# A change to a kernel

A Trainium2 kernel in Tile. Each change is traced through the code before it is run; then its result is given, and at the end why.

## The inputs

From the reference program:

~~~python
kernel_name = 'mk_adj_preln_d2_adj_128_7406d0'
~~~

The reference program's inputs, by name, type and shape:

~~~text
x: float32 [16, 1024, 128]
adj: float32 [16, 1024, 1024]
nodemask: int32 [16, 1024]
L0_gnn_Wq: float32 [128, 128]
L0_gnn_bq: float32 [128]
L0_gnn_Wk: float32 [128, 128]
L0_gnn_bk: float32 [128]
L0_gnn_Wv: float32 [128, 128]
L0_gnn_bv: float32 [128]
L0_gnn_Wo: float32 [128, 128]
L0_gnn_bo: float32 [128]
L1_gnn_Wr1: float32 [128, 128]
L1_gnn_Wx1: float32 [128, 128]
L1_gnn_b1: float32 [128]
L1_gnn_g1: float32 [128]
L1_gnn_be1: float32 [128]
L1_gnn_Wr2: float32 [128, 128]
L1_gnn_Wx2: float32 [128, 128]
L1_gnn_b2: float32 [128]
L1_gnn_g2: float32 [128]
L1_gnn_be2: float32 [128]
L1_gnn_Wr3: float32 [128, 128]
L1_gnn_Wx3: float32 [128, 128]
L1_gnn_b3: float32 [128]
L1_gnn_g3: float32 [128]
L1_gnn_be3: float32 [128]
L1_gnn_Wl: float32 [384, 128]
L1_gnn_bl: float32 [128]
~~~

## The kernel

This version passes the check below. Parts that the changes do not touch are left out, as marked.

~~~python
import math
from contextlib import ExitStack
import concourse.bass as bass
import concourse.tile as tile
from concourse import mybir
from concourse.masks import make_identity, make_upper_triangular
from concourse._compat import with_exitstack
F32 = mybir.dt.float32
BF = mybir.dt.bfloat16
F16 = mybir.dt.float16
U8 = mybir.dt.uint8
I32 = mybir.dt.int32
# ... lines 13 to 15 left out
PSUM = bass.MemoryType.PSUM
DRAM = bass.MemoryType.DRAM
P = 128
# ... lines 19 to 22 left out
ROUNDS = 7
# ... lines 24 to 26 left out
def swept(ctx: ExitStack, tc: tile.TileContext, t: dict, out: bass.AP, flag: bass.AP):
    nc = tc.nc
    x, adj, nodemask = t["x"], t["adj"], t["nodemask"]
    B, N, D = x.shape
    H = 8
    HD = D // H
    NB = N // P
    HB = NB // 2
    HN = N // 2
    const = ctx.enter_context(tc.tile_pool(name="const", bufs=1))
# ... lines 37 to 40 left out
    adjT_d = [[dram.tile([P, NB, HN], F32, name=f"adjT_d{b}_{c}") for c in range(2)] for b in range(B)]
    ident = const.tile([P, P], F32, name="ident")
    make_identity(nc, ident)
    ident_bf = const.tile([P, P], BF, name="ident_bf")
# ... lines 45 to 58 left out
    mr_d = [dram.tile([P, NB, N], BF, name=f"mr_d{b}") for b in range(B)]
    kill = const.tile([P, B, NB], F32, name="kill")
    mf = const.tile([P, B * NB], F32, name="mf")
    with ExitStack() as p1:
        pool = p1.enter_context(tc.tile_pool(name="p1", bufs=2))
        one = p1.enter_context(tc.tile_pool(name="p1one", bufs=1))
        small = p1.enter_context(tc.tile_pool(name="p1small", bufs=4))
        ps_s = p1.enter_context(tc.tile_pool(name="ps_s", bufs=2, space=PSUM))
        ps_o = p1.enter_context(tc.tile_pool(name="ps_o", bufs=1, space=PSUM))
        ps_m = p1.enter_context(tc.tile_pool(name="ps_m", bufs=1, space=PSUM))
        ps_d = p1.enter_context(tc.tile_pool(name="ps_d", bufs=1, space=PSUM))
        nr_i = small.tile([B * NB, P], I32, name="nr_i", bufs=1)
        nc.sync.dma_start(nr_i, nodemask.rearrange("b (k p) -> (b k) p", p=P))
        nr_f = small.tile([B * NB, P], F32, name="nr_f", tag="raw", bufs=1)
        nc.vector.tensor_copy(nr_f, nr_i)
        mps = ps_m.tile([P, 512], F32, name="mps", tag="m")
        nc.tensor.transpose(mps[:, : B * NB], nr_f, ident[: B * NB, : B * NB])
        nc.vector.tensor_copy(mf, mps[:, : B * NB])
        nc.vector.tensor_scalar(
            kill.rearrange("p b k -> p (b k)"), mf, 0.0, -1e5, ALU.is_equal, ALU.mult
        )
        wts = {}
        for name in ("Wq", "Wk", "Wv", "Wo"):
            raw = small.tile([P, D], F32, name=f"raw_{name}", tag="raw", bufs=1)
            nc.sync.dma_start(raw, t[f"L0_gnn_{name}"])
            wps = ps_m.tile([P, 512], F32, name=f"wps_{name}", tag="m")
            nc.tensor.transpose(wps[:, :D], raw, ident)
            wts[name] = one.tile([P, D], F32, name=name)
            nc.vector.tensor_copy(wts[name], wps[:, :D])
        bk = one.tile([P, 1], F32, name="bk")
        nc.sync.dma_start(bk, t["L0_gnn_bk"].rearrange("(d o) -> d o", o=1))
        own = one.tile([P, 2], F32, name="own")
        nc.vector.tensor_reduce(
            own,
            ident.rearrange("p (j g d) -> p g j d", g=2, d=HD),
            AX.XY,
            ALU.add,
        )
        bq = one.tile([P, 3], F32, name="bq")
        nc.sync.dma_start(bq[:, 2:3], t["L0_gnn_bq"].rearrange("(d o) -> d o", o=1))
        nc.vector.tensor_tensor(bq[:, 0:2], own, bq[:, 2:3].to_broadcast([P, 2]), ALU.mult)
        v1s = [one.tile([P, NB, H, 32], F32, name=f"v1_{i}") for i in range(2)]
        for v1 in v1s:
            nc.gpsimd.memset(v1, 0.0)
            nc.gpsimd.memset(v1[:, :, :, HD : HD + 1], 1.0)
        never = one.tile([P, P], BF, name="never")
        nc.vector.tensor_scalar(never, ident, -BIG, None, ALU.mult)
        signs = one.tile([P, NB, 2, B], F32, name="signs")
        zeros = one.tile([P, B * 2 * NB], F32, name="zeros")
        eps8 = one.tile([P, 32], F32, name="eps8")
        nc.vector.memset(eps8, 0.0)
        nc.vector.memset(eps8[:, HD : HD + 1], 1e-8)
        rden = one.tile([P, B * 2, HB, H], F32, name="rden")
        def layer_norm_relu(dst, src, name):
            st = small.tile([P, 3, NB], F32, name=f"st_{name}", tag="lnst", bufs=2)
            nc.vector.tensor_reduce(st[:, 0, :], src, AX.X, ALU.add)
            nc.vector.tensor_scalar(st[:, 0, :], st[:, 0, :], 1.0 / D, None, ALU.mult)
# ... lines 116 to 162 stand in the diff
                    nc.tensor.matmul(pv[:, i, :], hT[:, n : n + P], wts["Wv"], start=True, stop=True)
                for i in range(HB):
                    nc.vector.tensor_tensor(
                        v1[:, c * HB + i, :, :HD],
                        pv[:, i, :].rearrange("p (h d) -> p h d", d=HD),
# ... lines 168 to 184 stand in the diff
                        on[:, i, :, :].rearrange("p h d -> p (h d)"), oTs[g][:, i * P : (i + 1) * P], ident
                    )
                rd = rden[:, 2 * b + c, :, 4 * g : 4 * g + 4]
                nc.vector.reciprocal(rd.unsqueeze(3), on[:, :, :, HD : HD + 1])
                for i in range(HB):
# ... lines 190 to 196 stand in the diff
                    pc[:, i * P : (i + 1) * P], cx[:, i, :, :].rearrange("p h d -> p (h d)"), ident
# ... lines 198 to 224 stand in the diff
            late = None
            def values(acc, v1, m, g, es, ws):
                for j in range(4):
                    nc.tensor.matmul(
                        acc[32 * j : 32 * j + 32, g, :], v1[:, m, 2 * j + g, :],
                        ws[j // 2][:, j % 2, :], start=(m == 0), stop=False,
                    )
                for j in range(4):
                    nc.tensor.matmul(
                        acc[32 * j : 32 * j + 32, g, :], eps8,
                        es[j // 2][:, j % 2, :], start=False, stop=(m == NB - 1),
                    )
            turns = [(b, c, m) for b in range(B) for c in range(2) for m in range(NB)]
            tiles = {}
            def load(i):
                if i >= len(turns):
                    return
                b, c, m = turns[i]
                a = pool.tile([P, HB, P], F32, name=f"a_{b}_{c}_{m}", tag="a", bufs=3)
                nc.sync.dma_start(
                    a, adj[b, c * HN : (c + 1) * HN, m * P : (m + 1) * P].rearrange("(k p) m -> p k m", p=P)
                )
                tiles[i] = a
            def turn_over(i):
                if i >= len(turns):
                    return
                b, c, m = turns[i]
                a = tiles.pop(i)
                pa = ps_m.tile([P, 512], F32, name=f"pa_{b}_{c}_{m}", tag="m")
                for k in range(HB):
                    nc.tensor.transpose(pa[:, k * P : (k + 1) * P], a[:, k, :], ident)
# ... lines 256 to 262 stand in the diff
            turn_over(0)
            for i, (b, c, m) in enumerate(turns):
                mm = slice(m * P, (m + 1) * P)
                if m == 0:
# ... lines 267 to 274 stand in the diff
                    scs = [
                        ps_s.tile([P, 2, HN], F32, name=f"sc_{b}_{c}_{m}_{g}_{q}", tag="sc")
                        for q in range(2)
                    ]
                    for j in range(4):
                        nc.tensor.matmul(scs[j // 2][:, j % 2, :], never, nomask, start=True, stop=False)
                    for j in range(4):
                        rows = slice(32 * j, 32 * j + 32)
                        nc.tensor.matmul(
# ... lines 284 to 289 stand in the diff
                    for q in range(2):
                        e = pool.tile([P, 2, HN], F32, name=f"e_{b}_{c}_{m}_{g}_{q}", tag="e", bufs=4)
                        nc.scalar.activation(e, scs[q], AF.Exp, scale=1.0 / math.sqrt(HD))
                        es.append(e)
                    for q in range(2):
                        w = pool.tile([P, 2, HN], F32, name=f"w_{b}_{c}_{m}_{g}_{q}", tag="w", bufs=4)
                        nc.vector.tensor_tensor(w, es[q], aT.to_broadcast([P, 2, HN]), ALU.mult)
# ... lines 297 to 312 stand in the diff
        make_upper_triangular(nc, beyond, 1.0, diag=False)
        one_bf = one.tile([P, 1], BF, name="one_bf")
        nc.vector.memset(one_bf, 1.0)
        changed = one.tile([P, NB * B], F32, name="changed")
        MAGIC = 1.5 * 2.0**23
        def each(ap):
            return ap.unsqueeze(1).to_broadcast([P, B, P])
        def dilation():
            for k in range(NB):
                n0 = k * P
                n1 = n0 + P
                rk = one.tile([P, B, N + 2], BF, name=f"rk_{k}", tag="rk")
                nc.gpsimd.memset(rk[:, :, 0:2], 0)
                left = small.tile([P, B], F32, name=f"left_{k}", tag="left", bufs=2)
                right = signs[:, k, 1, :]
                if k == 0:
                    nc.vector.memset(left, 0.0)
# ... lines 330 to 342 stand in the diff
                        )
                        if n1 < N:
# ... lines 345 to 352 stand in the diff
                        )
                    yield 0.2 + 0.001 * n0, False
                dg = rk[:, :, 2 + n0 : 2 + n1]
                up = one.tile([P, B, P], BF, name=f"up_{k}", tag="up")
                go_on = one.tile([P, B, P], BF, name=f"go_on_{k}", tag="valid")
                nc.gpsimd.memset(go_on, 1.0)
                nc.gpsimd.memset(go_on[:, :, 0:1], 0.0)
                yield 0.0, True
                nc.vector.tensor_tensor(up, dg, each(upto), ALU.mult)
                w = one.tile([P, B, P], F16, name=f"w_{k}", tag="wd")
                nc.vector.tensor_tensor_scan(
                    w.rearrange("p b i -> p (b i)"),
                    go_on.rearrange("p b i -> p (b i)"),
                    up.rearrange("p b i -> p (b i)"),
                    0.0, ALU.mult, ALU.add,
                )
                yield 6.0, True
                valid = one.tile([P, B, P], BF, name=f"valid_{k}", tag="valid")
                pds = []
                for c in range(2):
                    pd = ps_d.tile([P, B // 2, P], BF, name=f"pd_{k}_{c}", tag="d")
                    for b in range(B // 2):
                        nc.tensor.transpose(pd[:, b, :], dg[:, c * B // 2 + b, :], ident_bf)
                    hb = slice(c * B // 2, (c + 1) * B // 2)
                    yield 0.0, True
                    nc.vector.tensor_tensor(valid[:, hb, :], pd, up[:, hb, :], ALU.mult)
                cs = small.tile([P, 6, B], F32, name=f"cs_{k}", tag="cs", bufs=2)
                total, most, half, onw, last1, prev = (cs[:, i, :] for i in range(6))
                nc.vector.tensor_copy(onw, w[:, :, P - 1])
                nc.vector.tensor_reduce(last1, dg, AX.X, ALU.add)
                nc.vector.tensor_tensor(total, left, right, ALU.add)
                nc.vector.tensor_tensor(total, total, last1, ALU.add)
                nc.vector.tensor_tensor(most, total, kill[:, :, k], ALU.add)
                nc.vector.tensor_tensor(onw, onw, right, ALU.add)
                nc.vector.scalar_tensor_tensor(half, total, -0.5, onw, ALU.mult, ALU.add)
                nc.vector.tensor_scalar(half, half, 0.25, None, ALU.add)
                nc.vector.tensor_scalar(last1, onw, 1024.0, None, ALU.add)
                yield 4.5, True
                nc.vector.tensor_tensor(valid, valid, each(beyond), ALU.mult)
                nc.vector.scalar_tensor_tensor(
                    w.rearrange("p b i -> p (b i)"), w.rearrange("p b i -> p (b i)"), 1024.0,
                    valid.rearrange("p b i -> p (b i)"), ALU.add, ALU.mult,
                )
                yield 3.5, True
                final = one.tile([P, B, P], BF, name=f"final_{k}", tag="up")
                nc.vector.tensor_tensor(
                    final, w, last1.unsqueeze(2).to_broadcast([P, B, P]), ALU.is_equal
                )
                yield 3.8, True
                hit = one.tile([P, B, P], BF, name=f"hit_{k}", tag="hit")
                gone = vb = None
                full = {2, ROUNDS - 1} if k < 5 else {0, 2, 4, ROUNDS - 1} if k == 5 else set(range(ROUNDS))
                rare = small.tile([P, B], F32, name=f"rare_{k}", tag="rare", bufs=2)
                nc.vector.memset(rare, 0.0)
                for r in range(ROUNDS):
                    v = small.tile([P, 6, B], F32, name=f"v_{k}_{r}", tag="v", bufs=2)
                    num, y, c, high, at, lost = (v[:, i, :] for i in range(6))
                    if gone is None:
# ... lines 411 to 418 left out
                    if r == ROUNDS - 1:
# ... lines 420 to 422 left out
                    nc.vector.scalar_tensor_tensor(at, high, -4096.0, c, ALU.mult, ALU.add)
                    nc.vector.tensor_scalar(at, at, 4096.0, None, ALU.add)
                    for b in range(B):
                        nc.vector.tensor_scalar(
                            hit[:, b, :], w[:, b, :], at[:, b : b + 1], None, ALU.is_equal
                        )
                    if r in full:
                        vb = small.tile([P, 2, B], BF, name=f"vb_{k}_{r}", tag="vb", bufs=2)
                        nc.vector.scalar_tensor_tensor(vb[:, 0, :], num, 1.5, high, ALU.is_gt, ALU.subtract)
                        nc.vector.scalar_tensor_tensor(c, y, 1024.0, c, ALU.add, ALU.is_gt)
                        nc.vector.tensor_tensor(vb[:, 1, :], c, high, ALU.mult)
                    yield 3.3, True
                    gone = ps_d.tile([P, 512], F32, name=f"gone_{k}_{r}", tag="d")
                    for b in range(B):
                        nc.tensor.matmul(gone[:, b : b + 1], hit[:, b, :], one_bf, start=True, stop=True)
                    if r in full:
                        for b in range(B):
                            g = gone[:, B + b : B + b + 1]
                            nc.tensor.matmul(g, valid[:, b, :], vb[:, 0, b : b + 1], start=True, stop=False)
                            nc.tensor.matmul(g, final[:, b, :], vb[:, 1, b : b + 1], start=False, stop=True)
                    yield 0.0, True
                th = small.tile([P, 4, B], F32, name=f"th_{k}", tag="th", bufs=2)
                num, mid_at, off, allof = (th[:, i, :] for i in range(4))
                high, lost = v[:, 3, :], v[:, 5, :]
                nc.vector.tensor_copy(rare, gone[:, B : 2 * B])
                nc.vector.tensor_tensor(lost, rare, gone[:, :B], ALU.add)
                nc.vector.tensor_tensor(changed[:, k * B : (k + 1) * B], lost, prev, ALU.not_equal)
                nc.vector.tensor_tensor(num, most, lost, ALU.subtract)
                nc.vector.tensor_scalar(high, num, 10.5, None, ALU.is_gt)
                nc.vector.scalar_tensor_tensor(allof, num, 1.5, high, ALU.is_gt, ALU.subtract)
                nc.vector.tensor_scalar(num, num, 0.5, 0.25, ALU.mult, ALU.add)
                nc.vector.tensor_scalar(num, num, MAGIC, MAGIC, ALU.add, ALU.subtract)
                nc.vector.tensor_scalar(mid_at, num, -3.0, 1024.0, ALU.mult, ALU.add)
                nc.vector.scalar_tensor_tensor(off, num, 1.0, high, ALU.add, ALU.mult)
                nc.vector.tensor_scalar(off, off, -1.0, None, ALU.add)
                vf = small.tile([P, 2, B], F32, name=f"vf_{k}", tag="vf", bufs=1)
                nc.vector.tensor_copy(vf, vb)
                pd = None
                for c in range(5):
                    dvs = []
                    if c < 4:
                        for b in range(4 * c, 4 * c + 4):
                            dv = small.tile([P, 2, P], BF, name=f"dv_{k}_{b}", tag="dv", bufs=4)
                            for q in range(2):
                                nc.vector.tensor_scalar(
                                    dv[:, q, :], ident_bf, vf[:, q, b : b + 1], None, ALU.mult
                                )
                            dvs.append(dv)
                    yield 1.5, True
                    if c < 4:
                        pd = ps_d.tile([P, 4, P], F32, name=f"pr_{k}_{c}", tag="d")
                        for i in range(4):
                            b = 4 * c + i
                            nc.tensor.matmul(pd[:, i, :], hit[:, b, :], ident_bf, start=True, stop=False)
                            nc.tensor.matmul(pd[:, i, :], valid[:, b, :], dvs[i][:, 0, :], start=False, stop=False)
                            nc.tensor.matmul(pd[:, i, :], final[:, b, :], dvs[i][:, 1, :], start=False, stop=True)
                        yield 0.0, True
# ... lines 480 to 487 stand in the diff
                        nc.vector.tensor_tensor_scan(
                            wrs[b], rk[:, b, 1 : N + 1], rk[:, b, 2:], -1023.0, ALU.add, ALU.add
                        )
# ... lines 491 to 518 stand in the diff
                        nc.sync.dma_start(mr_d[b][:, k, :n1], er[:, :n1])
                        if k > 0:
                            nc.sync.dma_start(mr_d[b][:, :k, n0:n1], et[:, :k, :])
                        if k + 1 < NB:
# ... lines 523 to 529 stand in the diff
            with tc.manual_schedule(
                engines={mybir.EngineType.PE, mybir.EngineType.Activation, mybir.EngineType.DVE}
            ):
                for i, _ in enumerate(attention()):
                    while spent < total * (i + 8) / n_att:
                        step = next(todo, None)
                        if step is None:
                            spent = total
                            break
                        spent += step[0]
                        if step[1]:
                            break
                for _ in todo:
                    pass
        beside_attention()
        still = small.tile([P, 3], F32, name="still", bufs=1)
        nc.vector.tensor_reduce(still[:, 0:1], changed, AX.X, ALU.add)
        rd = rden.rearrange("p a i h -> p (a i h)")
        fits = pool.tile([P, B * NB * H], F32, name="fits", tag="s")
        nc.vector.tensor_scalar(fits, rd, 1e25, None, ALU.is_le)
        nc.vector.scalar_tensor_tensor(
            fits, rd, 1e-30, fits, ALU.is_ge, ALU.mult, accum_out=still[:, 1:2]
        )
        nc.vector.tensor_scalar(still[:, 1:2], still[:, 1:2], -1.0, float(B * NB * H), ALU.mult, ALU.add)
        nc.vector.tensor_tensor(still[:, 0:1], still[:, 0:1], still[:, 1:2], ALU.add)
        nc.vector.tensor_reduce(still[:, 1:2], signs, AX.XYZ, ALU.add)
        nc.vector.tensor_reduce(still[:, 2:3], zeros, AX.X, ALU.add)
        nc.vector.tensor_tensor(still[:, 1:2], still[:, 1:2], still[:, 2:3], ALU.add)
        nc.vector.tensor_scalar(still[:, 1:2], still[:, 1:2], -float(B * NB * N), None, ALU.add)
        pf = ps_m.tile([P, 512], F32, name="pf", tag="m")
        nc.tensor.matmul(pf[:, :2], ones, still[:, 0:2], start=True, stop=True)
        bad = small.tile([1, 2], F32, name="bad", bufs=1)
        nc.vector.tensor_scalar(bad, pf[:1, :2], 0.0, None, ALU.not_equal)
        nc.vector.tensor_tensor(flag, bad[:, 0:1], bad[:, 1:2], ALU.max)
    const = ctx.enter_context(tc.tile_pool(name="const2", bufs=1))
    wts = {}
    for name in ("Wr1", "Wx1", "Wr2", "Wx2", "Wr3", "Wx3"):
        wts[name] = const.tile([P, D], F32, name=name)
        nc.sync.dma_start(wts[name], t[f"L1_gnn_{name}"])
    wl = const.tile([P, 3, D], F32, name="wl")
    nc.sync.dma_start(wl, t["L1_gnn_Wl"].rearrange("(i p) d -> p i d", p=P))
    vec = {n: bcast_vec(const, f"L1_gnn_{n}") for i in "123" for n in (f"b{i}", f"g{i}", f"be{i}")}
    bl_bc = bcast_vec(const, "L1_gnn_bl")
    bn_eps = const.tile([P, 1], F32, name="bn_eps")
    nc.vector.memset(bn_eps, BN_EPS)
    deg = const.tile([P, B * NB], F32, name="deg")
    rdeg = const.tile([P, B * NB], F32, name="rdeg")
    mf2 = const.tile([P, B * NB], F32, name="mf2")
    nc.vector.tensor_tensor(mf2, mf, mf, ALU.mult)
    pool = ctx.enter_context(tc.tile_pool(name="p2", bufs=2))
    small = ctx.enter_context(tc.tile_pool(name="p2small", bufs=3))
    ps = ctx.enter_context(tc.tile_pool(name="p2ps", bufs=1, space=PSUM))
    mh = ctx.enter_context(tc.tile_pool(name="mh", bufs=1))
    hs = [None] * B
    def dilated(b, c):
        aT = pool.tile([P, NB, HN], F32, name=f"aT0_{b}_{c}", tag="aT", bufs=3)
        for i in range(c * HB, (c + 1) * HB):
            ad = pool.tile([P, N], F32, name=f"adj_{b}_{i}", tag="ad", bufs=3)
            nc.sync.dma_start(ad, adj[b, i * P : (i + 1) * P, :])
            at = b * NB + i
            mr = pool.tile([P, N], BF, name=f"mr_{b}_{i}", tag="mr", bufs=3)
            nc.sync.dma_start(mr, mr_d[b][:, i, :])
            nc.vector.scalar_tensor_tensor(
                ad, mr, 0.0, ad, ALU.is_equal, ALU.mult, accum_out=deg[:, at : at + 1]
# ... lines 594 to 598 left out
            nc.scalar.copy(aT[:, :, ii : ii + P], pt)
        nc.sync.dma_start(adjT_d[b][c], aT)
        return aT
    def transposed(h, name):
        hT = pool.tile([P, N], F32, name=f"hT_{name}", tag="hT")
        for c in range(2):
# ... lines 605 to 607 left out
            nc.scalar.copy(hT[:, c * HN : (c + 1) * HN], pt[:, :HN])
        return hT
    def output_part(L, b, hT):
        prev = pool.tile([P, NB, D], F32, name=f"acc_{L}_{b}", tag="acc")
        nc.sync.dma_start(prev, x1_d[b] if L == 0 else acc_d[L - 1][b])
        cols = slice(b * NB, (b + 1) * NB)
# ... lines 614 to 617 left out
        for c in range(2):
            py = ps.tile([P, HB, D], F32, name=f"py_{L}_{b}_{c}", tag="y")
            for i in range(HB):
                n = (c * HB + i) * P
                nc.tensor.matmul(py[:, i, :], hT[:, n : n + P], wl[:, L, :], start=True, stop=True)
# ... lines 623 to 637 left out
    for L in range(3):
        wr, wx, bias = wts[f"Wr{L + 1}"], wts[f"Wx{L + 1}"], vec[f"b{L + 1}"]
        psum_m = ps.tile([P, HB * D], F32, name=f"psum_m{L}", tag="stat")
        for b in range(B):
            cols = slice(b * NB, (b + 1) * NB)
# ... lines 643 to 649 left out
            else:
                aTs = []
                for c in range(2):
                    aT = pool.tile([P, NB, HN], F32, name=f"aT_{L}_{b}_{c}", tag="aT", bufs=3)
                    nc.sync.dma_start(aT, adjT_d[b][c])
                    aTs.append(aT)
                h = normalised(L - 1, b, gr)
            hT = transposed(h, f"{L}_{b}")
            if L > 0:
                output_part(L - 1, b, hT)
            gT = pool.tile([P, N], F32, name=f"gT_{L}_{b}", tag="gT")
            for c in range(2):
                pg = ps.tile([P, 512], F32, name=f"pg_{L}_{b}_{c}", tag="g")
                for j in range(NB):
                    nc.tensor.matmul(
                        pg[:, :HN], h[:, j, :], aTs[c][:, j, :], start=(j == 0), stop=(j == NB - 1)
                    )
                nc.scalar.copy(gT[:, c * HN : (c + 1) * HN], pg[:, :HN])
            if L == 0:
                hs[b] = mh.tile([P, NB, D], F32, name=f"hs{b}")
            for c in range(2):
                pa = ps.tile([P, HB, D], F32, name=f"pa_{L}_{b}_{c}", tag="a")
                pb = ps.tile([P, HB, D], F32, name=f"pb_{L}_{b}_{c}", tag="b")
                for i in range(HB):
                    n = (c * HB + i) * P
                    nc.tensor.matmul(pa[:, i, :], gT[:, n : n + P], wr, start=True, stop=True)
                    nc.tensor.matmul(pb[:, i, :], hT[:, n : n + P], wx, start=True, stop=True)
                k0 = b * NB + c * HB
                o = pool.tile([P, HB, D], F32, name=f"o_{L}_{b}_{c}", tag="o")
                nc.vector.tensor_tensor(o, pa, last(rdeg[:, k0 : k0 + HB], D), ALU.mult)
                nc.vector.tensor_tensor(o, o, pb, ALU.add)
                nc.gpsimd.tensor_tensor(o, o, mid(bias, HB), ALU.add)
# ... lines 682 to 691 left out
                nc.scalar.activation(hn, o, AF.Relu)
# ... lines 693 to 717 left out
        nc.scalar.activation(gr, gr, AF.Sqrt, bias=bn_eps, scale=1.0 / (B * N))
# ... lines 719 to 724 left out
def walked(ctx: ExitStack, tc: tile.TileContext, t: dict, out: bass.AP):
    nc = tc.nc
    x, adj, nodemask = t["x"], t["adj"], t["nodemask"]
    B, N, D = x.shape
    H = 8
    HD = D // H
    NB = N // P
    HB = NB // 2
    HN = N // 2
    NTRI = tri(NB)
    const = ctx.enter_context(tc.tile_pool(name="g_const", bufs=1))
# ... lines 736 to 739 left out
    adjT_d = [[dram.tile([P, NB, HN], F32, name=f"adjT_d{b}_{c}") for c in range(2)] for b in range(B)]
    ident = const.tile([P, P], F32, name="ident")
    make_identity(nc, ident)
    ident_bf = const.tile([P, P], BF, name="ident_bf")
# ... lines 744 to 759 left out
    kill = const.tile([B, N], BF, name="kill")
    mf = const.tile([P, B * NB], F32, name="mf")
    with ExitStack() as p1:
        pool = p1.enter_context(tc.tile_pool(name="g_p1", bufs=2))
        one = p1.enter_context(tc.tile_pool(name="g_p1one", bufs=1))
# ... lines 765 to 768 left out
        ps_m = p1.enter_context(tc.tile_pool(name="g_ps_m", bufs=1, space=PSUM))
# ... lines 770 to 779 left out
        wts = {}
        for name in ("Wq", "Wk", "Wv", "Wo"):
# ... lines 782 to 785 left out
            wts[name] = one.tile([P, D], F32, name=name)
            nc.vector.tensor_copy(wts[name], wps[:, :D])
# ... lines 788 to 798 left out
        def layer_norm_relu(dst, src, name):
# ... lines 800 to 806 left out
            nc.scalar.activation(st[:, 2, :], st[:, 1, :], AF.Sqrt, bias=ln_eps, scale=1.0 / D)
# ... lines 808 to 811 left out
        def attention():
            for b in range(B):
                xt = pool.tile([P, NB, D], F32, name=f"xt_{b}", tag="xin")
# ... lines 815 to 818 left out
                hT = pool.tile([P, N], F32, name=f"hT_{b}", tag="nomask")
                for c in range(2):
# ... lines 821 to 823 left out
                    nc.scalar.copy(hT[:, c * HN : (c + 1) * HN], pt[:, :HN])
                yield
                qT = one.tile([P, N], F32, name=f"qT_{b}", tag="qT")
                kT = one.tile([P, N], F32, name=f"kT_{b}", tag="kT")
                for dst, w, v in ((qT, wts["Wq"], bq), (kT, wts["Wk"], bk)):
                    for c in range(2):
                        pq = ps_m.tile([P, 512], F32, name=f"pq_{b}_{c}", tag="m")
                        nc.tensor.matmul(
                            pq[:, :HN], w, hT[:, c * HN : (c + 1) * HN], start=True, stop=True
                        )
                        nc.scalar.activation(
                            dst[:, c * HN : (c + 1) * HN], pq[:, :HN], AF.Identity, bias=v
                        )
                yield
                for c in range(2):
                    pv = ps_m.tile([P, 512], F32, name=f"pv_{b}_{c}", tag="m")
                    for i in range(HB):
                        n = (c * HB + i) * P
                        nc.tensor.matmul(
                            pv[:, i * D : (i + 1) * D], hT[:, n : n + P], wts["Wv"], start=True, stop=True
# ... lines 844 to 851 left out
                yield
                for k in range(NB):
                    at = pool.tile([P, N], F32, name=f"at_{b}_{k}", tag="at")
                    nc.sync.dma_start(at, adj[b, k * P : (k + 1) * P, :])
                    nomask = pool.tile([P, N], F32, name=f"nomask_{b}_{k}", tag="nomask")
                    nc.vector.tensor_scalar(nomask, at, 0.0, -BIG, ALU.is_equal, ALU.mult)
                    zs = small.tile([P, H], F32, name=f"zs_{b}_{k}", tag="zs")
                    qm = pool.tile([P, H, P], F32, name=f"qm_{b}_{k}", tag="qm")
                    nc.gpsimd.tensor_tensor(
                        qm, mid(qT[:, k * P : (k + 1) * P], H), last(own, P), ALU.mult
                    )
                    po = ps_o.tile([P, 2, P], F32, name=f"po_{b}_{k}", tag="po")
                    for hh in range(H):
                        g, r = hh // 4, 32 * (hh % 4)
                        sc = ps_s.tile([P, N], F32, name=f"sc_{b}_{k}_{hh}", tag="sc")
                        for c in range(2):
                            nc.tensor.matmul(
                                sc[:, c * HN : (c + 1) * HN],
                                qm[:, hh, :],
                                kT[:, c * HN : (c + 1) * HN],
# ... lines 872 to 876 left out
                        nc.vector.tensor_tensor_reduce(
                            s, sc, nomask, -1.0 / math.sqrt(HD), 3e38, ALU.add, ALU.min, mn
                        )
                        nc.scalar.activation(
                            s, s, AF.Exp, bias=mn, scale=-1.0, accum_out=zs[:, hh : hh + 1]
                        )
                        nc.gpsimd.tensor_tensor(s, s, at, ALU.mult)
# ... lines 884 to 887 left out
                        nc.scalar.copy(wT, pt)
# ... lines 889 to 892 left out
                        yield
                    oT = small.tile([P, 2, P], F32, name=f"oT_{b}_{k}", tag="oT", bufs=2)
                    nc.scalar.copy(oT, po)
# ... lines 896 to 912 left out
                    nc.scalar.copy(cxT, pc[:, :P])
                    pr = ps_m.tile([P, 512], F32, name=f"pr_{b}_{k}", tag="m")
                    nc.tensor.matmul(pr[:, :D], cxT, wts["Wo"], start=True, stop=True)
# ... lines 916 to 920 left out
                yield
        def dilation():
            dg = one.tile([B, P, P + 2], U8, name="dg")
            nc.vector.memset(dg, 0)
            for k in range(NB):
                n0 = k * P
                n1 = n0 + P
                rk = one.tile([P, B, N + 1], U8, name=f"rk_{k}", tag="rk")
# ... lines 929 to 931 left out
                low = slice(tri(k) * P, tri(k) * P + n0)
                for b in range(B):
                    ad = pool.tile([P, N], F32, name=f"ad_{k}_{b}", tag="rows", bufs=3)
                    nc.sync.dma_start(ad, adj[b, n0:n1, :])
                    if k > 0:
                        nc.vector.scalar_tensor_tensor(
                            rk[:, b, 1 : 1 + n0], ad[:, :n0], 0.0, mtri[b][:, low],
                            ALU.is_gt, ALU.is_gt, accum_out=cnt[:, 0, b : b + 1],
# ... lines 940 to 943 left out
                    if n1 < N:
                        nc.vector.tensor_scalar(
                            rk[:, b, 1 + n1 :], ad[:, n1:], 0.0, None, ALU.is_gt, ALU.add,
                            accum_out=cnt[:, 1, b : b + 1],
                        )
                    nc.sync.dma_start(dg[b : b + 1, :, 1 : 1 + P], rk[:, b, 1 + n0 : 1 + n1])
                    yield
# ... lines 951 to 960 left out
                for n in range(P):
# ... lines 962 to 985 left out
                    yield
# ... lines 987 to 993 left out
                for b in range(B):
# ... lines 995 to 1004 left out
                    er = pool.tile([P, N], BF, name=f"er_{k}_{b}", tag="er")
                    eh = er[:, n0:]
# ... lines 1007 to 1009 left out
                    pe = ps_m.tile([P, NB, P], BF, name=f"pe_{k}_{b}", tag="m")
                    for j in range(k, NB):
                        nc.tensor.transpose(pe[:, j, :], er[:, j * P : (j + 1) * P], ident_bf)
                    diag = mtri[b][:, (tri(k) + k) * P : (tri(k) + k + 1) * P]
                    nc.vector.tensor_tensor(diag, pe[:, k, :], er[:, n0:n1], ALU.max)
                    for j in range(k + 1, NB):
                        nc.scalar.copy(mtri[b][:, (tri(j) + k) * P : (tri(j) + k + 1) * P], pe[:, j, :])
                    yield
# ... lines 1018 to 1020 left out
        done = 0
        for i, _ in enumerate(attention()):
            while done * n_att < (i + 1) * n_dil:
                next(todo, None)
                done += 1
        for _ in todo:
            pass
    const = ctx.enter_context(tc.tile_pool(name="g_const2", bufs=1))
    wts = {}
    for name in ("Wr1", "Wx1", "Wr2", "Wx2", "Wr3", "Wx3"):
        wts[name] = const.tile([P, D], F32, name=name)
        nc.sync.dma_start(wts[name], t[f"L1_gnn_{name}"])
# ... lines 1033 to 1045 left out
    ps = ctx.enter_context(tc.tile_pool(name="g_p2ps", bufs=1, space=PSUM))
    hs = [None] * B
    def dilated(b, c):
        aT = pool.tile([P, NB, HN], F32, name=f"aT0_{b}_{c}", tag="aT", bufs=3)
        for i in range(c * HB, (c + 1) * HB):
            ad = pool.tile([P, N], F32, name=f"adj_{b}_{i}", tag="ad", bufs=3)
            nc.sync.dma_start(ad, adj[b, i * P : (i + 1) * P, :])
            n1 = (i + 1) * P
            at = b * NB + i
            if i + 1 < NB:
                pm = ps.tile([P, NB, P], BF, name=f"pm_{b}_{i}", tag="m")
# ... lines 1057 to 1060 left out
                nc.vector.scalar_tensor_tensor(
                    ad[:, n1:], pm[:, i + 1 :, :].rearrange("p j n -> p (j n)"), 0.0, ad[:, n1:],
                    ALU.is_equal, ALU.mult, accum_out=deg[:, at, 1:2],
                )
            nc.vector.scalar_tensor_tensor(
                ad[:, :n1], mtri[b][:, tri(i) * P : tri(i + 1) * P], 0.0, ad[:, :n1],
                ALU.is_equal, ALU.mult, accum_out=deg[:, at, 0:1],
# ... lines 1068 to 1072 left out
            nc.scalar.copy(aT[:, :, ii : ii + P], pt)
        nc.sync.dma_start(adjT_d[b][c], aT)
        return aT
    def transposed(h, name):
        hT = pool.tile([P, N], F32, name=f"hT_{name}", tag="hT")
        for c in range(2):
# ... lines 1079 to 1081 left out
            nc.scalar.copy(hT[:, c * HN : (c + 1) * HN], pt[:, :HN])
        return hT
    def output_part(L, b, hT):
        prev = pool.tile([P, NB, D], F32, name=f"acc_{L}_{b}", tag="acc")
        nc.sync.dma_start(prev, x1_d[b] if L == 0 else acc_d[L - 1][b])
        cols = slice(b * NB, (b + 1) * NB)
# ... lines 1088 to 1091 left out
        for c in range(2):
            py = ps.tile([P, HB, D], F32, name=f"py_{L}_{b}_{c}", tag="y")
            for i in range(HB):
                n = (c * HB + i) * P
                nc.tensor.matmul(py[:, i, :], hT[:, n : n + P], wl[:, L, :], start=True, stop=True)
# ... lines 1097 to 1112 left out
    for L in range(3):
        wr, wx, bias = wts[f"Wr{L + 1}"], wts[f"Wx{L + 1}"], vec[f"b{L + 1}"]
        psum_m = ps.tile([P, HB * D], F32, name=f"psum_m{L}", tag="stat")
        for b in range(B):
            cols = slice(b * NB, (b + 1) * NB)
            if L == 0:
                h = pool.tile([P, NB, D], F32, name=f"h0in_{b}", tag="h0in")
                nc.sync.dma_start(h, h0_d[b])
                mbf[b] = pool.tile([P, NTRI * P], BF, name=f"mbf_{b}", tag="mbf", bufs=1)
# ... lines 1122 to 1127 left out
            else:
                aTs = []
                for c in range(2):
                    aT = pool.tile([P, NB, HN], F32, name=f"aT_{L}_{b}_{c}", tag="aT", bufs=3)
                    nc.sync.dma_start(aT, adjT_d[b][c])
                    aTs.append(aT)
                h = normalised(L - 1, b, gr)
            hT = transposed(h, f"{L}_{b}")
            if L > 0:
                output_part(L - 1, b, hT)
            gT = pool.tile([P, N], F32, name=f"gT_{L}_{b}", tag="gT")
            for c in range(2):
                pg = ps.tile([P, 512], F32, name=f"pg_{L}_{b}_{c}", tag="g")
                for j in range(NB):
                    nc.tensor.matmul(
                        pg[:, :HN], h[:, j, :], aTs[c][:, j, :], start=(j == 0), stop=(j == NB - 1)
                    )
                nc.scalar.copy(gT[:, c * HN : (c + 1) * HN], pg[:, :HN])
            if L == 0:
                hs[b] = mh.tile([P, NB, D], F32, name=f"hs{b}", tag="mh")
            for c in range(2):
                pa = ps.tile([P, HB, D], F32, name=f"pa_{L}_{b}_{c}", tag="a")
                pb = ps.tile([P, HB, D], F32, name=f"pb_{L}_{b}_{c}", tag="b")
                for i in range(HB):
                    n = (c * HB + i) * P
                    nc.tensor.matmul(pa[:, i, :], gT[:, n : n + P], wr, start=True, stop=True)
                    nc.tensor.matmul(pb[:, i, :], hT[:, n : n + P], wx, start=True, stop=True)
                k0 = b * NB + c * HB
                o = pool.tile([P, HB, D], F32, name=f"o_{L}_{b}_{c}", tag="o")
                nc.vector.tensor_tensor(o, pa, last(rdeg[:, k0 : k0 + HB], D), ALU.mult)
                nc.vector.tensor_tensor(o, o, pb, ALU.add)
                nc.gpsimd.tensor_tensor(o, o, mid(bias, HB), ALU.add)
# ... lines 1160 to 1169 left out
                nc.scalar.activation(hn, o, AF.Relu)
# ... lines 1171 to 1195 left out
        nc.scalar.activation(gr, gr, AF.Sqrt, bias=bn_eps, scale=1.0 / (B * N))
# ... lines 1197 to 1227 left out
~~~

## The check

Each version is built for the chip and then run in the instruction-level simulator with its race detector on. The run must end, and the outputs must be finite and agree with the reference within bounds. A version can fail by a data race, a semaphore race, a deadlock, NaN or inf, wrong values, a read of memory that it has not written, or a refusal by the build. The simulator fills memory that was never written with NaN and refuses most reads of bytes that still belong to an earlier tile. Tile gives a tile its slot at its first write; tiles of one tag take their slots in the order in which the code first writes them, while other ready work may be reordered; a deadlock over slots is found when the kernel is built.

## Change 1, to the kernel above

~~~diff
--- before.py
+++ after.py
@@ -116,47 +116,47 @@
             nc.vector.tensor_tensor(dst, src, last(st[:, 0, :], D), ALU.subtract)
             sq = pool.tile([P, NB, D], F32, name=f"sq_{name}", tag="s")
             nc.gpsimd.tensor_tensor(sq, dst, dst, ALU.mult)
-            yield
+            yield False
             nc.vector.tensor_reduce(st[:, 1, :], sq, AX.X, ALU.add)
-            yield
+            yield False
             nc.scalar.activation(st[:, 2, :], st[:, 1, :], AF.Sqrt, bias=ln_eps, scale=1.0 / D)
-            yield
+            yield False
             nc.vector.reciprocal(st[:, 1, :], st[:, 2, :])
             nc.vector.scalar_tensor_tensor(
                 dst, dst, 0.0, last(st[:, 1, :], D), ALU.max, ALU.mult
             )
-            yield
         def prepare(b):
+            yield False
             xt = pool.tile([P, NB, D], F32, name=f"xt_{b}", tag="xin")
             nc.sync.dma_start(xt, x[b].rearrange("(k p) d -> p k d", p=P))
-            yield
             h = pool.tile([P, NB, D], F32, name=f"h_{b}", tag="s")
             yield from layer_norm_relu(h, xt, f"a{b}")
             nc.gpsimd.tensor_tensor(xt, xt, mid(bo_bc, NB), ALU.add)
             hT = one.tile([P, N], F32, name=f"hT_{b}", tag="hT")
             for c in range(2):
+                yield True
                 pt = ps_m.tile([P, 512], F32, name=f"pt_{b}_{c}", tag="m")
                 for i in range(HB):
                     nc.tensor.transpose(pt[:, i * P : (i + 1) * P], h[:, c * HB + i, :], ident)
                 nc.scalar.copy(hT[:, c * HN : (c + 1) * HN], pt[:, :HN])
-                yield
             qTs = [pool.tile([P, 2, HN], F32, name=f"qT_{b}_{c}", tag="qT", bufs=3) for c in range(2)]
             kT = pool.tile([P, N], F32, name=f"kT_{b}", tag="kT")
             for c in range(2):
                 cc = slice(c * HN, (c + 1) * HN)
+                yield True
                 pq = ps_m.tile([P, 512], F32, name=f"pq_{b}_{c}", tag="m")
                 nc.tensor.matmul(pq, wts["Wq"], hT[:, cc], start=True, stop=True)
                 for g in range(2):
                     nc.scalar.activation(
                         qTs[c][:, g, :], pq, AF.Identity, bias=bq[:, g : g + 1], scale=own[:, g : g + 1]
                     )
-                yield
+                yield True
                 pk = ps_m.tile([P, 512], F32, name=f"pk_{b}_{c}", tag="m")
                 nc.tensor.matmul(pk, wts["Wk"], hT[:, cc], start=True, stop=True)
                 nc.scalar.activation(kT[:, cc], pk, AF.Identity, bias=bk)
-                yield
             v1 = v1s[b % 2]
             for c in range(2):
+                yield True
                 pv = ps_m.tile([P, HB, D], F32, name=f"pv_{b}_{c}", tag="m")
                 for i in range(HB):
                     n = (c * HB + i) * P
@@ -168,17 +168,17 @@
                         bv_bc.rearrange("p (h d) -> p h d", d=HD),
                         ALU.add,
                     )
-                yield
             ready[b] = (xt, qTs, kT, v1)
         def conclude(b, c, acc, xt):
+            yield False
             cx = small.tile([P, HB, H, HD], F32, name=f"cx_{b}_{c}", tag="cx", bufs=1)
             oTs = []
             for g in range(2):
                 oT = small.tile([P, HN], F32, name=f"oT_{b}_{c}_{g}", tag="oT", bufs=2)
                 nc.scalar.copy(oT, acc[:, g, :])
                 oTs.append(oT)
-            yield
             for g in range(2):
+                yield True
                 on = ps_m.tile([P, HB, 4, 32], F32, name=f"on_{b}_{c}_{g}", tag="m")
                 for i in range(HB):
                     nc.tensor.transpose(
@@ -190,7 +190,7 @@
                     nc.vector.tensor_tensor(
                         cx[:, i, g::2, :], on[:, i, :, :HD], last(rd[:, i, :], HD), ALU.mult
                     )
-                yield
+            yield True
             pc = ps_m.tile([P, 512], F32, name=f"pc_{b}_{c}", tag="m")
             for i in range(HB):
                 nc.tensor.transpose(
@@ -198,27 +198,29 @@
                 )
             cxT = small.tile([P, HN], F32, name=f"cxT_{b}_{c}", tag="oT", bufs=2)
             nc.scalar.copy(cxT, pc)
-            yield
+            yield True
             pr = ps_m.tile([P, HB, D], F32, name=f"pr_{b}_{c}", tag="m")
             for i in range(HB):
                 nc.tensor.matmul(pr[:, i, :], cxT[:, i * P : (i + 1) * P], wts["Wo"], start=True, stop=True)
             part = xt[:, c * HB : (c + 1) * HB, :]
             nc.vector.tensor_tensor(part, part, pr, ALU.add)
-            yield
             if c == 1:
+                yield False
                 nc.sync.dma_start(x1_d[b], xt)
                 h0 = pool.tile([P, NB, D], F32, name=f"h0_{b}", tag="s")
                 yield from layer_norm_relu(h0, xt, f"b{b}")
                 nc.sync.dma_start(h0_d[b], h0)
         ready = {}
         beside = []
-        def one_step():
-            while beside:
-                try:
-                    next(beside[0])
-                    return
-                except StopIteration:
+        def take_on(steps, at):
+            beside.insert(at, [steps, next(steps)])
+        def one_step(psum):
+            if beside and (psum or not beside[0][1]):
+                needs = next(beside[0][0], None)
+                if needs is None:
                     beside.pop(0)
+                else:
+                    beside[0][1] = needs
         def attention():
             for _ in prepare(0):
                 pass
@@ -256,7 +258,7 @@
                 aT = pool.tile([P, 1, HN], F32, name=f"aT_{b}_{c}_{m}", tag="aT", bufs=3)
                 nc.scalar.copy(aT[:, 0, :], pa)
                 nomask = pool.tile([P, HN], BF, name=f"nomask_{b}_{c}_{m}", tag="nomask", bufs=3)
-                nc.scalar.activation(nomask, pa, AF.Relu, bias=1.0, scale=-1e38, accum_out=zeros[:, i : i + 1])
+                nc.scalar.activation(nomask, aT[:, 0, :], AF.Relu, bias=1.0, scale=-1e38, accum_out=zeros[:, i : i + 1])
                 tiles[i] = (aT, nomask)
             load(0)
             load(1)
@@ -267,8 +269,8 @@
                     if c == 0:
                         xt, qTs, kT, v1 = ready.pop(b)
                     acc = ps_o.tile([P, 2, HN], F32, name=f"acc_{b}_{c}", tag="acc")
-                if c == 0 and m == HB and b + 1 < B:
-                    beside.append(prepare(b + 1))
+                if c == 0 and m == 2 and b + 1 < B:
+                    take_on(prepare(b + 1), len(beside))
                 load(i + 2)
                 aT, nomask = tiles.pop(i)
                 for g in range(2):
@@ -284,6 +286,8 @@
                             scs[j // 2][:, j % 2, :], kT[rows, mm], qTs[c][rows, g, :],
                             start=False, stop=True, tile_position=(32 * j, 0),
                         )
+                    if g == 0 and m % 2 == 1:
+                        one_step(True)
                     if late:
                         values(*late)
                     es, ws = [], []
@@ -297,16 +301,18 @@
                         ws.append(w)
                     late = (acc, v1, m, g, es, ws)
                     if m == 0 and g == 0 and i > 0:
-                        beside.insert(0, conclude(*done))
+                        take_on(conclude(*done), 0)
                     if g == 0:
                         turn_over(i + 1)
-                    one_step()
+                    else:
+                        one_step(True)
+                    one_step(False)
                     yield
                 done = (b, c, acc, xt)
             values(*late)
-            beside.insert(0, conclude(*done))
+            take_on(conclude(*done), 0)
             while beside:
-                one_step()
+                one_step(True)
         upto = one.tile([P, P], BF, name="upto")
         make_upper_triangular(nc, upto, 1.0, diag=True)
         beyond = one.tile([P, P], BF, name="beyond")
@@ -330,13 +336,13 @@
                 if n1 == N:
                     nc.vector.memset(right, 0.0)
                 gls = {}
-                for i in range(B + 1):
+                for i in range(B + 2):
                     if i < B:
                         b = i
                         ad = pool.tile([P, N], F32, name=f"ad_{k}_{b}", tag="ad", bufs=2)
                         nc.sync.dma_start(ad, adj[b, n0:n1, :])
                         if k > 0:
-                            gls[b] = pool.tile([P, N], BF, name=f"gl_{k}_{b}", tag="gl", bufs=2)
+                            gls[b] = pool.tile([P, N], BF, name=f"gl_{k}_{b}", tag="gl", bufs=3)
                             nc.sync.dma_start(gls[b][:, :n0], mr_d[b][:, k, :n0])
                         nc.scalar.activation(
                             rk[:, b, 2 : 2 + n1], ad[:, :n1], AF.Sign, accum_out=signs[:, k, 0, b : b + 1]
@@ -345,8 +351,8 @@
                             nc.scalar.activation(
                                 rk[:, b, 2 + n1 :], ad[:, n1:], AF.Sign, accum_out=right[:, b : b + 1]
                             )
-                    if i > 0 and k > 0:
-                        b = i - 1
+                    if i > 1 and k > 0:
+                        b = i - 2
                         part = rk[:, b, 2 : 2 + n0]
                         nc.vector.scalar_tensor_tensor(
                             part, part, 0.0, gls.pop(b)[:, :n0], ALU.add, ALU.is_gt, accum_out=left[:, b : b + 1]
@@ -480,8 +486,8 @@
                         nc.vector.tensor_tensor(
                             dg[:, 4 * c : 4 * c + 4, :], dg[:, 4 * c : 4 * c + 4, :], pd, ALU.subtract
                         )
-                wrs, gms, ers, pes, ets = {}, {}, {}, {}, {}
-                for i in range(B + 5):
+                wrs, gms, ers, ets = {}, {}, {}, {}
+                for i in range(B + 4):
                     b = i
                     if b < B:
                         wrs[b] = pool.tile([P, N], F16, name=f"wr_{k}_{b}", tag="wr", bufs=3)
@@ -491,28 +497,26 @@
                     b = i - 1
                     if 0 <= b < B:
                         if k > 0:
-                            gms[b] = pool.tile([P, N], BF, name=f"gm_{k}_{b}", tag="gl", bufs=2)
+                            gms[b] = pool.tile([P, N], BF, name=f"gm_{k}_{b}", tag="gl", bufs=3)
                             nc.sync.dma_start(gms[b][:, :n0], mr_d[b][:, k, :n0])
                         nc.scalar.activation(wrs[b], wrs[b], AF.Abs, bias=mid_at[:, b : b + 1])
                     b = i - 2
                     if 0 <= b < B:
-                        er = ers[b] = pool.tile([P, N], BF, name=f"er_{k}_{b}", tag="er", bufs=4)
+                        er = ers[b] = pool.tile([P, N], BF, name=f"er_{k}_{b}", tag="er", bufs=3)
                         nc.vector.tensor_scalar(
                             er, wrs.pop(b), off[:, b : b + 1], allof[:, b : b + 1], ALU.is_equal, ALU.max
                         )
                         nc.vector.tensor_tensor(er, er, rk[:, b, 2:], ALU.mult)
                         if k > 0:
                             nc.vector.tensor_tensor(er[:, :n0], er[:, :n0], gms.pop(b)[:, :n0], ALU.max)
-                    b = i - 4
-                    if 0 <= b < B:
-                        ets[b] = pool.tile([P, NB, P], BF, name=f"et_{k}_{b}", tag="et", bufs=2)
-                        nc.scalar.copy(ets[b], pes.pop(b))
                     b = i - 3
                     if 0 <= b < B:
-                        pe = pes[b] = ps_d.tile([P, NB, P], BF, name=f"pe_{k}_{b}", tag="d")
+                        pe = ps_d.tile([P, NB, P], BF, name=f"pe_{k}_{b}", tag="d")
                         for j in range(NB):
                             nc.tensor.transpose(pe[:, j, :], ers[b][:, j * P : (j + 1) * P], ident_bf)
-                    b = i - 5
+                        ets[b] = pool.tile([P, NB, P], BF, name=f"et_{k}_{b}", tag="et", bufs=2)
+                        nc.scalar.copy(ets[b], pe)
+                    b = i - 4
                     if 0 <= b < B:
                         er, et = ers.pop(b), ets.pop(b)
                         nc.vector.tensor_tensor(er[:, n0:n1], er[:, n0:n1], et[:, k, :], ALU.max)
@@ -523,7 +527,7 @@
                             nc.sync.dma_start(mr_d[b][:, k + 1 :, n0:n1], et[:, k + 1 :, :])
                     yield (4.0 if i < B else 1.0), True
         def beside_attention():
-            total = NB * (17 * 0.65 + 20 + ROUNDS * 3.3 + 7.5 + 21 * 3.3)
+            total = NB * (18 * 0.65 + 20 + ROUNDS * 3.3 + 7.5 + 20 * 3.4)
             n_att = 2 * B * 2 * NB
             todo = dilation()
             spent = 0.0
~~~

### Trace

1. The hunks in order.
 - `layer_norm_relu`: bare yields become `yield False`; the last yield is dropped.
 - `prepare`, `conclude`: yields now stand before each segment and say whether it needs the one-bank PSUM tag "m" (True) or not (False).
 - `one_step(psum)`, `take_on`: `beside` holds pairs of generator and need.
 - `turn_over`: `nomask` reads `aT[:, 0, :]` in SBUF instead of `pa` in PSUM.
 - Turn loop: `prepare(b + 1)` starts at m == 2 rather than m == HB, and up to four `one_step` calls fall in a turn.
 - Dilation load: the loop grows to B + 2, "gl" gets bufs=3, and the consumer lags by 2.
 - Dilation finish: "gl" bufs=3, "er" bufs 4 to 3, `pes` removed, copy to `et` in the same trip as the transposes, loop B + 4.
 - `total`: a pacing constant only.

2. Sizes. `pq` is [P, 512] and is written from `hT[:, cc]` of width HN, so HN = 512, N = 1024, NB = 8, HB = 4. The loop `if c < 4: for b in range(4 * c, 4 * c + 4)` gives B = 16.

3. Generator protocol. `take_on` runs `next(steps)`; both `prepare` and `conclude` begin with `yield False`, so nothing is emitted and the need is False. `one_step` calls `next(beside[0][0], None)`; a finished generator gives None and is popped. False is not None, so `if needs is None` keeps the two apart. `for _ in prepare(0): pass` still exhausts the first one. The final `while beside: one_step(True)` always advances, so it ends.

4. Is `ready[b + 1]` set before `ready.pop(b)`? Steady case, b ≥ 1. `conclude(b-1, 1)` enters at (b,0,0): oT copies by the False call, `on` g0 at g=1, `on` g1 and `pc` in m=1, `pr` and the first norm segment in m=2, reduce, sqrt and the end in m=3. `prepare(b+1)` then does its load and first norm segment in m=3 g1, reduce in m=4 g0, sqrt and reciprocal in m=4 g1, pt0 and pt1 in m=5, pq0 in m=6, pk0 and pq1 in m=7. With c=1, `conclude(b, 0)` goes in front and is finished at m=2; pk1 and pv0 run in m=3, pv1 in m=4. `ready` is set at (b,1,4), before (b+1,0,0). No KeyError.

5. The moved start touches "qT": `qTs = [pool.tile(..., tag="qT", bufs=3) for c in range(2)]`. Two tiles per b, three slots. qT_0_0 and qT_0_1 take two in `prepare(0)`; qT_1_0 takes the third at pq0; qT_1_1 needs the release of qT_0_0. The readers of qT_0_0 are the score matmuls `kT[rows, mm], qTs[c][rows, g, :]` for c = 0, every m from 0 to 7, both g. The question is whether qT_1_1's first write is emitted before the last of these.

6. Steady case: pq1 of `prepare(b+1)` runs at the end of (b,0,7), g=1, after that turn's g=1 score matmuls. The last reader of qT_b_0 is therefore already emitted, so this suspicion closes for b ≥ 1, by the position of `else: one_step(True)` after the scores.

7. First case, b = 0. At (0,0,0) `i > 0` is false, so no `conclude` stands in `beside` when `prepare(1)` enters at (0,0,2). By hand:
 - m=2, g=0: `one_step(False)` runs load and first norm segment. g=1: `one_step(True)` reduce, `one_step(False)` sqrt.
 - m=3, g=0: the odd-m `one_step(True)` runs the reciprocal segment and stops at `yield True`; the False call does nothing. g=1: pt0.
 - m=4, g=1: pt1.
 - m=5, g=0: pq0 (qT_1_0, third slot). g=1: pk0.
 - m=6, g=1: pq1, whose activations `qTs[c][:, g, :], pq, AF.Identity` first write qT_1_1.
So that write is emitted in turn m=6, while qT_0_0 is still to be read in turn m=7.

8. Can the write be put off? The loop runs under `tc.manual_schedule(engines={PE, Activation, DVE})`, so on those three engines the order is that of the code. The Trainium skill's PSUM page says ScalarE's queue is strict FIFO and that matmuls start and complete in program order. ScalarE therefore holds at the qT_1_1 activation until qT_0_0 is released, and nothing emitted later on ScalarE overtakes it.

9. Does PE reach the last read of qT_0_0 without ScalarE? Score tiles come from `ps_s`, bufs=2, and each g takes both (`for q in range(2)`). For (0,0,6), g=1, the exps precede the one_step, so both slots are freed. The `nomask` and `aT` of turn 7 were made by `turn_over(7)` in turn 6, g=0. So the scores of (0,0,7), g=0 run and fill both slots. The scores of g=1 need those two slots back, which requires `nc.scalar.activation(e, scs[q], AF.Exp...)` of (0,0,7), g=0. Those exps stand on ScalarE behind the held qT_1_1 activation, which waits for the g=1 scores. The cycle is ScalarE qT_1_1 → PE scores (0,0,7,1) → ScalarE exps (0,0,7,0) → behind qT_1_1. It closes.

10. Old pacing as a check: start at m=4 with one step per g gave xt, three norm steps, reciprocal, pt0, pt1, pq0 as the eight steps of m=4..7. pq1 then fell in c=1, after every read of qT_0_0. The earlier start and the extra calls move it.

11. Remaining places.
 - `nomask` reads `aT`, written by the copy just before it on the same data; Tile orders that dependence and the values are the same.
 - "gl" load: at trip i tiles i, i-1, i-2 live, three slots. Finish loop: gm i-1 and i-2, two live.
 - "er": tiles i-2, i-3, i-4 live in a trip, three slots; er(i-5) was stored in the previous trip and its DMA waits on nothing later.
 - "et": tile i-3 is written while i-4 is pending, two slots.
 - `pe` on "d" is copied out in its own trip, so the single bank is free before the yield.
 - SBUF: "gl" gains one 2 KiB tile per partition and "er" loses one; net zero.
 - "xin": xt_{b+1} takes the slot of xt_{b-1}, whose `conclude` has ended in step 4.
 - `v1s[b % 2]`: v1 of b+1 overwrites that of b-1, long consumed.

12. Weighing. Every later place holds. The slot cycle of steps 7 to 9 does not depend on timing: on the fixed engine orders there is no fourth "qT" slot, and the wait chain returns to itself at (0,0,7). It is met when the kernel is built and scheduled, before any value is computed. The forecast is a deadlock over the "qT" slots; the remaining doubt is whether the manual schedule really holds ScalarE to code order.

Verdict before the run: it deadlocks (chance of passing: 7 in 100).

### Result

The version deadlocked.

~~~text
DeadlockException: Deadlock detected!
Tile xt_2_2482 (needed by I-2483, InstDMACopy from kernel.py::131) is waiting for a slot of tag 'xin' of pool 'p1' (bufs=2); all of that tag's slots are held by xt_0_282, xt_1_608.
Tile rk_1_3195 (needed by I-3196, InstMemset from kernel.py::331) is waiting for a slot of tag 'rk' of pool 'p1one' (bufs=1); all of that tag's slots are held by rk_0_387.
Tile ad_1_2_3210 (needed by I-3211, InstDMACopy from kernel.py::343) is waiting for a slot of tag 'ad' of pool 'p1' (bufs=2); all of that tag's slots are held by ad_1_0_3198, ad_1_1_3204.
Tile go_on_1_3351 (needed by I-3352, InstMemset from kernel.py::364) is waiting for a slot of tag 'valid' of pool 'p1one' (bufs=1); all of that tag's slots are held by valid_0_525.
Tile a_0_1_3_1364 (needed by I-1365, InstDMACopy from kernel.py::246) is waiting for a slot of tag 'a' of pool 'p1' (bufs=3); all of that tag's slots are held by a_0_1_0_987, a_0_1_1_1128, a_0_1_2_1245.
Tile qT_1_1_846 (needed by I-1101, InstActivation from kernel.py::150) is waiting for a slot of tag 'qT' of pool 'p1' (bufs=3); all of that tag's slots are held by qT_0_0_309, qT_0_1_310, qT_1_0_845.
Tile pk_1_1_1140 (needed by I-1141, InstMatmult from kernel.py::155) is waiting for a slot of tag 'm' of pool 'ps_m' (bufs=1); all of that tag's slots are held by pq_1_1_1099.
If the tiles on a line above must be live at the same time, raise bufs= for their tag or give some of them another tag.
  line 1228, in kernel: with tile.TileContext(nc) as tc:
~~~

## Trying a fix

Steps 7 to 9 found this: qT_1_1_846, first written by I-1101, waits at bufs=3 behind qT_0_0_309, still due for reading in turn (0,0,7). The other lines follow from it. Only prepare(1) lacks a conclude before it, so only its start needs to move.

~~~diff
--- before.py
+++ after.py
@@ -270,5 +270,5 @@
                         xt, qTs, kT, v1 = ready.pop(b)
                     acc = ps_o.tile([P, 2, HN], F32, name=f"acc_{b}_{c}", tag="acc")
-                if c == 0 and m == 2 and b + 1 < B:
+                if c == 0 and m == (HB if b == 0 else 2) and b + 1 < B:
                     take_on(prepare(b + 1), len(beside))
                 load(i + 2)
~~~

From m=4 the first prepare reaches pt0 in m=5, pt1 in m=6, pq0 and pk0 in m=7. conclude(0,0) then goes first, so pq1 falls in (0,1,3), after all reads of qT_0_0, and ready[1] is set in (0,1,5). Later batches keep the start at m=2, with pq1 after the last scores of c=0. No space is added. The remaining risk is a second fault in code left out. Chance of passing: 88 in 100.

The patched version passed the check.

The run confirms that the deadlock is gone and that no second fault lay behind it; the patched version was not run on a chip. The patch cures the fault for the check. It gives up the early start of `prepare(1)` only: pq1 then falls in (0,1,3), while `prepare(2)` and later ones still start at m = 2. The hunks on "gl", "er" and "et" passed together with the rest, and no run tested one alone.

## Why change 1 failed

The code sets the rule: a batch writes two "qT" tiles into three slots, so the first write of the next batch's second tile waits for the last score matmul that reads the current batch's c = 0 tile. That write may not be emitted where this matmul, on an engine held to code order, depends on work that stands behind the write; emitting it after the matmul is always safe in this respect. The first kernel had the same three slots, protected by its start at `m == HB` and one step per g.

PE stops before the g = 1 scores of turn m = 7. pq_1_1 keeps the only "m" slot until ScalarE has read it, so pk_1_1's matmul, emitted by the odd-m `one_step(True)` after the g = 0 scores, waits. The scores that would free the "qT" slot come behind it.

On a chip. The build stops while the instructions are being ordered, so no program exists and nothing reaches a chip.

The trace in hindsight. The forecast was right. Step 7 decided it: its count puts qT_1_1's first write at m = 6, g = 1, and the ids bear that out, since pq_1_1_1099 lies between a_0_1_0_987 (loaded at m = 6) and a_0_1_1_1128 (m = 7). Step 9 is incomplete: its cycle through the `ps_s` slots closes, but PE stops earlier, at pk_1_1 on tag "m". Step 8 leaned on an assumption about `manual_schedule`; the deadlock fits it but does not settle the doubt left in step 12, because the cycle through pk_1_1 closes with PE alone held to code order. Steps 4 and 6 hold for b ≥ 1: the patched version keeps that pacing and passed. The clean findings of step 11 on "gl", "er" and "et" concern lines that the patched version leaves unchanged.

To carry over. When interleaved work is started earlier or stepped faster on engines held to code order, recount for every batch whose pacing differs, above all the first, where nothing stands ahead of it in the list, at which turn each tile is first written, and compare that with the last read of the tile whose slot it needs.
